# A change to a kernel

A Trainium2 kernel in raw Bass. Each change is traced through the code before it is run; then its result is given, and at the end why.

## The inputs

From the reference program:

~~~python
kernel_name = 'mk_prb_d1_jaxref_r8_384e9b'
_drawn_inputs = setup_inputs
def setup_inputs(seed: int=0):
    np.random.seed(seed)
    _w = jnp.asarray
    def _L0_attn_setup():
        import math
        import jax, jax.numpy as jnp
        import numpy as np
        B, N, D = (4, 512, 128)
        H, M = (16, 64)
        HD = D // H
        EPS = 1e-06
        def favor_features(data, proj):
            hd = data.shape[-1]
            m = proj.shape[0]
            dn = data / math.sqrt(hd)
            norm_sq = 0.5 * jnp.sum(dn * dn, axis=-1, keepdims=True)
            comb = jnp.einsum('bhnd,md->bhnm', dn, proj) - norm_sq
            comb = comb - jnp.max(comb, axis=-1, keepdims=True)
            return jnp.exp(comb) / math.sqrt(m) + EPS
        key = jax.random.key(seed)
        ks = jax.random.split(key, 6)
        x = jax.random.normal(ks[0], (B, N, D), dtype=jnp.float32)
        qkv_w = jax.random.normal(ks[1], (3 * D, D), dtype=jnp.float32) * (1.0 / math.sqrt(D))
        qkv_b = jnp.zeros((3 * D,), dtype=jnp.float32)
        proj_w = jax.random.normal(ks[2], (D, D), dtype=jnp.float32) * (1.0 / math.sqrt(D))
        proj_b = jnp.zeros((D,), dtype=jnp.float32)
        pm = jax.random.normal(ks[3], (M, HD), dtype=jnp.float32)
        pm = pm / jnp.linalg.norm(pm, axis=-1, keepdims=True)
        return {'x': x, 'qkv_w': qkv_w, 'qkv_b': qkv_b, 'proj_w': proj_w, 'proj_b': proj_b, 'projection_matrix': pm}
    _L0_attn_in = _L0_attn_setup()
    def _L0_ffn_setup():
        import jax, jax.numpy as jnp
        import numpy as np
        E = 8
        D = 128
        H = 256
        TOP_K = 2
        key = jax.random.key(seed)
        k_x, k_g, k_w1, k_w2 = jax.random.split(key, 4)
        B, S = (4, 256)
        inp = {'input': jax.random.normal(k_x, (B, S, D), dtype=jnp.float32), 'Wg': jax.random.normal(k_g, (D, E), dtype=jnp.float32) * 0.02, 'W1': jax.random.normal(k_w1, (E, D, H), dtype=jnp.float32) * 0.02, 'b1': jnp.zeros((E, H), dtype=jnp.float32), 'W2': jax.random.normal(k_w2, (E, H, D), dtype=jnp.float32) * 0.02, 'b2': jnp.zeros((E, D), dtype=jnp.float32)}
        return inp
    _L0_ffn_in = _L0_ffn_setup()
    _d = {'L0_attn_x': _L0_attn_in['x'], 'L0_attn_qkv_w': _L0_attn_in['qkv_w'], 'L0_attn_qkv_b': _L0_attn_in['qkv_b'], 'L0_attn_proj_w': _L0_attn_in['proj_w'], 'L0_attn_proj_b': _L0_attn_in['proj_b'], 'L0_attn_projection_matrix': _L0_attn_in['projection_matrix'], 'L0_ffn_Wg': _L0_ffn_in['Wg'], 'L0_ffn_W1': _L0_ffn_in['W1'], 'L0_ffn_b1': _L0_ffn_in['b1'], 'L0_ffn_W2': _L0_ffn_in['W2'], 'L0_ffn_b2': _L0_ffn_in['b2']}
    _x0 = _d['L0_attn_x']
    _d['L0_attn_x'] = jax.random.normal(jax.random.fold_in(jax.random.key(seed), 1), (8, 1024, 128), dtype=_x0.dtype)
    del _x0
    return _d
def setup_inputs(seed=0):
    import zlib
    import numpy as np
    out = dict(_drawn_inputs(seed))
    spreads = {'L0_attn_qkv_b': (0.0, 0.1),
     'L0_attn_proj_b': (0.0, 0.1),
     'L0_ffn_b1': (0.0, 0.538),
     'L0_ffn_b2': (0.0, 0.1)}
    factors = {'L0_attn_projection_matrix': 8.0}
    for name, (base, spread) in spreads.items():
        noise = np.random.default_rng([zlib.crc32(name.encode()), seed]).standard_normal(out[name].shape)
        drawn = base * np.exp(spread * noise) if base else spread * noise
        out[name] = jnp.asarray(drawn.astype(out[name].dtype))
    for name, factor in factors.items():
        out[name] = (out[name] * factor).astype(out[name].dtype)
    return out
~~~

## The kernel

This version passes the check below. Parts that the changes do not touch are left out, as marked.

~~~python
import concourse.bass as bass
from concourse import mybir
from collections import namedtuple
from contextlib import ExitStack
F32 = mybir.dt.float32
F16 = mybir.dt.float16
I32 = mybir.dt.int32
U32 = mybir.dt.uint32
ALU = mybir.AluOpType
ACT = mybir.ActivationFunctionType
AX = mybir.AxisListType
def favor_moe_block(nc, x, wk2, wq2, wvg, bk2, bq2, bv, wp, bp, feat, sel, split, ident, w1, b1, w2, b2, lanes, tile_no, below, ones, out):
    NB, S, D = x.shape
    P = 128
    BT = 4
    BW = BT * P
    NBLK = NB * S // BW
    PER = S // BW
# ... lines 19 to 25 left out
    UN = NH * BT
# ... lines 27 to 33 left out
    TILES = NB * S * K // TR + E - 1
    REGION = NB * S + TR
# ... lines 36 to 46 left out
    with ExitStack() as ctx:
# ... lines 48 to 74 left out
        acc = sb("acc", [P, NBLK, BW])
        xnT_all = sb("xnT_all", [P, NBLK, BW])
        top_all = sb("top_all", [P, K, NBLK * BT])
        scores = sb("scores", [P, K, NBLK * BT])
        slots_all = sb("slots_all", [P, NBLK, K * BT])
        y_slots = sb("y_slots", [P, NBLK, K * BT], U32)
        kv_all = sb("kv_all", [P, NB, NP, 2, 2 * C], F16)
        xb = sb("xb", [P, PER, BT, D])
        xn = sb("xn", [P, PER, BT, D])
        stat, mv = sb("stat", [P, BT, 6]), sb("mv", [P, BT, 2])
        veps, rstd = sb("veps", [P, BT]), sb("rstd", [P, BT])
        xnT = sb("xnT", [P, PER, BW])
        part_hi = sb("part_hi", [P, NH, BW], F16)
        stack = sb("stack", [P, PER, NH, BW], F16)
        v32 = sb("v32", [P, 2, 2 * P])
        v16 = sb("v16", [P, PER, BT, NP, 2, 2 * C], F16)
        NE = 8
        e_hi = sb("e_hi", [P, NE, FW], F16)
        e_32 = sb("e_32", [P, NE, FW])
        e_lo = sb("e_lo", [P, NE, FW], F16)
        NM = 4
        mx = sb("mx", [P, NM, HH])
        mx16 = sb("mx16", [P, NM, P], F16)
        mxT = sb("mxT", [P, 2, P], F16)
        mxT_q = sb("mxT_q", [P, PER, NH, BW], F16)
        kv_low, kv32 = sb("kv_low", [P, NP, 2 * C]), sb("kv32", [P, NP, 2 * C])
        kv_now = sb("kv_now", [P, NP, 2, 2 * C], F16)
        den = sb("den", [P, 2, 2, H])
        attn = sb("attn", [P, BT, D])
        attnT = sb("attnT", [P, BW])
        res = sb("res", [P, PER, BW])
        lg = sb("lg", [P, PER, BT, E])
        lg2, tmp2, tmp, key = sb("lg2", [P, BT, E]), sb("tmp2", [P, BT, E]), sb("tmp", [P, K, BT, E]), sb("key", [P, BT])
        one = sb("one", [P, K, BT, E])
        chosen = sb("chosen", [P, BT + 1, E], F16)
        rank = sb("rank", [P, PER, BT + 1, E])
        slot32, slot = sb("slot32", [P, K * BT]), sb("slot", [P, PER, K * BT], U32)
        cnt, steps_of, over = sb("cnt", [P, E]), sb("steps_of", [P, E]), sb("over", [P, E])
        tab = sb("tab", [P, 2 * 72 + E], I32)
        NX = 4
        x_tile = sb("x_tile", [P, NX, TT, D])
        xt_hi, xt_lo = sb("xt_hi", [P, 2, TR], F16), sb("xt_lo", [P, 2, TR], F16)
        hid = [sb("hid0", [P, 2, TR]), sb("hid1", [P, 2, TR])]
        y_tile = sb("y_tile", [P, NX, TT, D])
        y_got = sb("y_got", [P, PER, K * BT, D])
        moe = xb[:, 0]
        x_rows = nc.dram_tensor("x_rows", [ROWS, D], F32, kind="Internal").ap()
        y_rows = nc.dram_tensor("y_rows", [TILES * TR, D], F32, kind="Internal").ap()
        bank = [ctx.enter_context(nc.psum_tensor(f"bank{n}", [P, 512], F32)) for n in range(8)]
        block = ctx.enter_context(nc.Block())
        w_in, s_const, pow_const = sem("w_in"), sem("s_const"), sem("pow_const")
        x_in = [sem(f"x_in{k}") for k in range(PER)]
        stats_done, rstd_done, xn_ready, acc_ready = sem("stats_done"), sem("rstd_done"), sem("xn_ready"), sem("acc_ready")
        xT_done, xT_kept, kT_done, khi_done, kst_ready = sem("xT_done"), sem("xT_kept"), sem("kT_done"), sem("khi_done"), sem("kst_ready")
        v_done, v_taken, vhi_done, vlo_done = sem("v_done"), sem("v_taken"), sem("vhi_done"), sem("vlo_done")
        feat_done, mx_ready, mxT_done, mxT_ready, shifted = sem("feat_done"), sem("mx_ready"), sem("mxT_done"), sem("mxT_ready"), sem("shifted")
        exp_done, dp_free, elo_ready, e_free = sem("exp_done"), sem("dp_free"), sem("elo_ready"), sem("e_free")
        kvlow_done, kv_taken, kvhi_done, kv_split = sem("kvlow_done"), sem("kv_taken"), sem("kvhi_done"), sem("kv_split")
        dve_step = sem("dve_step")
        ln_step, mx_step, qmx_step, nrm_step, mxh_step, qmxh_step = [sem(n) for n in ("ln_step", "mx_step", "qmx_step", "nrm_step", "mxh_step", "qmxh_step")]
        act_step = sem("act_step")
        routed, e2_done = sem("routed"), sem("e2_done")
        choice_step, chosen_ready, rank_done, rank_ready, scattered = sem("choice_step"), sem("chosen_ready"), sem("rank_done"), sem("rank_ready"), [sem(f"scattered{k}") for k in range(PER)]
        tab_ready, zeroed = sem("tab_ready"), sem("zeroed")
        tile_in, y_stored = [sem(f"tile_in{n}") for n in range(4)], [sem(f"y_stored{n}") for n in range(4)]
        tile_turned, thi_done, tlo_done = sem("tile_turned"), sem("thi_done"), sem("tlo_done")
        z_done, h_ready = [sem("z0_done"), sem("z1_done")], [sem("h0_ready"), sem("h1_ready")]
        y_done, y_kept, whi_done, w_ready = sem("y_done"), sem("y_kept"), sem("whi_done"), sem("w_ready")
        slots_kept, y_slots_ready, slot_step, slot_part, slot_ready, gathered, moe_half, moe_ready = sem("slots_kept"), sem("y_slots_ready"), sem("slot_step"), sem("slot_part"), sem("slot_ready"), [sem(f"gathered{k}") for k in range(PER)], sem("moe_half"), sem("moe_ready")
        qT_done, qhi_done, qst_ready = sem("qT_done"), sem("qhi_done"), sem("qst_ready")
        qf_done, qmx_ready, qmxT_done, qmxT_ready = sem("qf_done"), sem("qmx_ready"), sem("qmxT_done"), sem("qmxT_ready")
        qs_done, qexp_done, qlo_ready, qe_free, qs_free = sem("qs_done"), sem("qexp_done"), sem("qlo_ready"), sem("qe_free"), sem("qs_free")
        kv_now_ready, attn_ready, aT_done, aT_ready, proj_done, res_ready = (
            sem("kv_now_ready"), sem("attn_ready"), sem("aT_done"), sem("aT_ready"), sem("proj_done"), sem("res_ready"))
        out_done = [sem(f"out_done{k}") for k in range(PER)]
        dp = bank[0:4]
        xk, vb, mt, kvb = bank[4], bank[5], bank[6], bank[7]
        mt16 = mt[:, 0:64].bitcast(F16)
        kv_ps = kvb[:, 0:NP * 4 * C].rearrange("p (n s c) -> p n s c", n=NP, s=2)
        tm, fm, ob = bank[0:2], bank[2:4], bank[4:6]
        qb = bank[7]
        rank_ps = vb[:, 2 * (D + E):2 * (D + E) + (BT + 1) * E]
        xt_ps, z_ps, y_ps = bank[0:2], [bank[2:4], bank[6:8]], bank[4:6]
        def turned(b, s):
# ... lines 159 to 165 stand in the diff
        Q1_STEP, AT_STEP, PROJ_STEP, Q0_STEP = 0, 4, 5, 6
        WAITS_W = 16 * 20
        def load_weights(eng):
            for dst, src in ((wk_sb[:], wk2), (wvg_sb[:], wvg), (bk_sb[:], bk2), (low_rows[:], split),
                             (feat_sb[:], feat), (sel_sb[:], sel), (ident_sb[:], ident), (bv_sb[:], bv),
                             (bp_sb[:], bp), (wq_sb[:], wq2), (bq_sb[:], bq2), (wp_sb[:], wp),
                             (w1_sb[:], w1), (b1_sb[:], b1), (w2_sb[:], w2), (b2_sb[:], b2), (lanes_sb[:], lanes),
                             (tile_no_sb[:], tile_no), (below_sb[:], below), (ones_sb[:], ones)):
                eng.dma_start(dst, src).then_inc(w_in, 16)
        Block = namedtuple("Block", "n k batch")
        def after(b, ahead=1):
            for _ in range(ahead):
                b = Block(b.n + 1, (b.k + 1) % PER, b.batch + 1 if b.k == PER - 1 else b.batch)
            return None if type(b.n) is int and b.n >= NBLK else b
        def over_blocks(eng, body, ahead):
            body(Block(0, 0, 0))
            pairs = (NBLK - 1 - ahead) // PER
            with eng.Fori(0, pairs) as i:
                body(Block(PER * i + 1, 1, i))
                body(Block(PER * i + 2, 0, i + 1))
            for n in range(PER * pairs + 1, NBLK):
                body(Block(n, n % PER, n // PER))
        def step_of(b, s, lag, units):
            u = s - lag
            if u >= 0:
                return b, u
            if type(b.n) is int and b.n == 0:
                return None
            return Block(b.n - 1, (b.k + 1) % PER, b.batch if b.k else b.batch - 1), u + units
        ONE = 1
        from_one = [kv_taken, mxT_ready, kv_split, attn_ready, aT_done, res_ready] + out_done
        Tile = namedtuple("Tile", "n g i")
        def tile(n):
            return Tile(n, n // NX, n % NX)
        def later(j, by):
            if type(j.n) is int:
                return tile(j.n + by) if j.n + by < TILES else None
            return Tile(j.n + by, j.g + (j.i + by) // NX, (j.i + by) % NX)
        def over_tiles(eng, body, ahead):
            groups = (TILES - ahead) // NX
            for n in range(NX):
                body(tile(n))
            with eng.Fori(1, groups) as g:
                for i in range(NX):
                    body(Tile(NX * g + i, g, i))
            for n in range(NX * groups, TILES):
                body(tile(n))
        def expert_of(eng, j):
            return eng.value_load(tab[0:1, bass.ds(j.n, 1)], min_val=0, max_val=E - 1)
        def row_of(eng, j):
            return eng.value_load(tab[0:1, bass.ds(j.n + 72, 1)], min_val=0, max_val=ROWS - TR)
        @block.sync
        def _(sp):
            for s in from_one:
                nc.sync.sem_inc(s, ONE)
            for k in range(PER):
                sp.dma_start(xb[:, k], xv[:, k]).then_inc(x_in[k], 16)
            load_weights(sp)
            sp.wait_ge(s_const, 2)
            for n in range(SPARE // P):
                sp.dma_start(x_rows[E * REGION + n * P:E * REGION + (n + 1) * P], zeros[:]).then_inc(zeroed, 16)
            with sp.Fori(1, NB) as i:
                for k in range(PER):
                    sp.wait_ge(xn_ready, PER * i + k - PER + 1)
                    sp.wait_ge(acc_ready, PER * i + k - PER + 1)
                    sp.dma_start(xb[:, k], xv[:, bass.ds(PER * i + k, 1)].rearrange("p o t d -> p (o t) d")).then_inc(x_in[k], 16)
            sp.wait_ge(tab_ready, 1)
            for e in range(E):
                row = sp.value_load(tab[0:1, 144 + e:145 + e], min_val=0, max_val=ROWS - TR)
                for t in range(TT):
                    sp.dma_start(x_rows[bass.ds(row + t * P, P)], zeros[:]).then_inc(zeroed, 16)
            sp.wait_ge(zeroed, 16 * (SPARE // P + E * TT))
            for k in range(PER):
                sp.wait_ge(scattered[k], 16 * K * BT * NB)
            def rows(ap, row):
                return ap[bass.ds(row, TR)].rearrange("(t p) d -> p t d", p=P)
            def load_tile(j):
                row = row_of(sp, j)
# ... lines 244 to 254 left out
            with sp.Fori(0, NB) as i:
                for k in range(PER):
                    sp.wait_ge(res_ready, ONE + PER * i + k + 1)
                    sp.dma_start(ov[:, bass.ds(PER * i + k, 1)].rearrange("p o t d -> p (o t) d"),
                                 res[:, k].rearrange("p (t d) -> p t d", t=BT)).then_inc(out_done[k], 16)
            for k in range(PER):
                sp.wait_ge(out_done[k], ONE + 16 * NB)
        @block.gpsimd
        def _(pool):
            nc.gpsimd.memset(half_pow[:], -0.5).then_inc(pow_const, 1)
            pool.wait_ge(pow_const, 1)
            pool.wait_ge(s_const, 2)
            pool.wait_ge(w_in, WAITS_W)
            def rstds(b):
                pool.wait_ge(stats_done, b.n + 1)
                nc.gpsimd.tensor_tensor(out=rstd[:], in0=veps[:], in1=half_pow[:], op=ALU.pow).then_inc(rstd_done, 1)
            def residual(b):
                pool.wait_ge(x_in[b.k], 16 * b.batch + 16)
                nc.gpsimd.tensor_tensor(out=acc[:, bass.ds(b.n, 1)].rearrange("p o (t d) -> p (o t) d", d=D), in0=xb[:, b.k],
                                        in1=bp_sb[:].unsqueeze(1).to_broadcast([P, BT, D]), op=ALU.add).then_inc(acc_ready, 1)
            def values_low(b, j):
                pool.wait_ge(vhi_done, 2 * b.n + j + 1)
                d = v16[:, b.k, 2 * j:2 * j + 2].rearrange("p t n s (h c) -> p (t n) s h c", h=2)
                nc.gpsimd.tensor_tensor(out=d[:, :, 1, :, 0:HD], in0=v32[:, j].rearrange("p (n h c) -> p n h c", h=2, c=HD),
                                        in1=d[:, :, 0, :, 0:HD], op=ALU.subtract).then_inc(vlo_done, 1)
            def dispatch(b):
                pool.wait_ge(slot_ready, b.n + 1)
                nc.gpsimd.tensor_copy(slots_all[:, bass.ds(b.n, 1)].rearrange("p o n -> p (o n)"), slot[:, b.k]).then_inc(slots_kept, 1)
                for t in range(BT):
                    for r in range(K):
                        pool.indirect_dma_start(x_rows[:, :], bass.IndirectOffsetOnAxis(ap=slot[:, b.k, r * BT + t:r * BT + t + 1], axis=0),
                                                xn[:, b.k, t], None).then_inc(scattered[b.k], 16)
            def body(b):
                nb = after(b)
                if nb:
                    rstds(nb)
                    residual(nb)
                dispatch(b)
                if nb:
                    for j in range(2):
                        values_low(nb, j)
            z = Block(0, 0, 0)
            rstds(z)
            residual(z)
            for j in range(2):
                values_low(z, j)
            over_blocks(pool, body, 1)
            for n in range(NX):
                pool.wait_ge(y_stored[n], 16 * len(range(n, TILES, NX)))
            def slots_of(b):
                nc.gpsimd.tensor_copy(slot[:, b.k], y_slots[:, bass.ds(b.n, 1)].rearrange("p o n -> p (o n)")).then_inc(slot_step, 1)
            def gather(b):
                pool.wait_ge(slot_step, b.n + 1)
                if not (type(b.n) is int and b.n < 2):
                    pool.wait_ge(moe_ready, b.n - 1)
                if after(b):
                    if not (type(b.n) is int and b.n == 0):
                        pool.wait_ge(gathered[1 - b.k], 16 * K * BT * after(b).batch)
                    slots_of(after(b))
                for n in range(K * BT):
                    pool.indirect_dma_start(y_got[:, b.k, n], None, y_rows[:, :],
                                            bass.IndirectOffsetOnAxis(ap=slot[:, b.k, n:n + 1], axis=0)).then_inc(gathered[b.k], 16)
            pool.wait_ge(y_slots_ready, 1)
            slots_of(z)
            over_blocks(pool, gather, 1)
        @block.scalar
        def _(act):
            nc.scalar.sem_inc(dp_free, 4)
            act.wait_ge(w_in, WAITS_W)
            act.wait_ge(s_const, 2)
            def keep_xT(b):
                act.wait_ge(xT_done, b.n + 1)
                nc.scalar.activation(xnT[:, b.k], xk[:, :], ACT.Copy)
                nc.scalar.activation(xnT_all[:, bass.ds(b.n, 1)].rearrange("p o n -> p (o n)"), xk[:, :], ACT.Copy).then_inc(xT_kept, 1)
            def keys_high(b, a):
                act.wait_ge(kT_done, NH * b.n + a + 1)
                nc.scalar.activation(part_hi[:, a], xk[:, :], ACT.Identity, scale=low_rows[:, 0:1],
                                     bias=bk_low[:, a:a + 1]).then_inc(khi_done, 1)
            def values_high(b, j):
                act.wait_ge(v_taken, 2 * b.n + j + 1)
# ... lines 335 to 343 stand in the diff
                nc.scalar.activation(e_32[:, u % NE], dp[u % 4][:, :], ACT.Exp, bias=lift_sb[:, 0:1])\
                    .then_inc(dp_free, 1)
            def batch_high(batch):
                act.wait_ge(e_free, NE + UN * PER * (batch + 1))
                nc.scalar.activation(kv_low[:], kv_ps[:, :, 1, :], ACT.Copy, scale=KV_SCALE).then_inc(kvlow_done, 1)
                act.wait_ge(kv_taken, ONE + batch + 1)
                kd = kv_all[:, bass.ds(batch, 1)].rearrange("p o n s c -> p (o n) s c")
                for g in range(2):
                    r, c = slice(64 * g, 64 * g + 64), slice(C * g, C * g + C)
                    nc.scalar.activation(kd[r, :, 0, c], kv32[r, :, c], ACT.Copy).then_inc(kvhi_done, 1)
            def body(b):
                nb = after(b)
# ... lines 356 to 361 stand in the diff
                        keep_xT(nb)
                    if nb and s == KT_STEP:
                        keys_high(nb, 0)
                    if nb and s == KT_STEP + 1:
                        keys_high(nb, 1)
                        values_high(nb, 0)
                        values_high(nb, 1)
            keep_xT(Block(0, 0, 0))
            keys_high(Block(0, 0, 0), 0)
            keys_high(Block(0, 0, 0), 1)
# ... lines 372 to 379 stand in the diff
            nc.scalar.sem_inc(qs_free, 2)
            def queries_high(b, a):
                act.wait_ge(qT_done, NH * b.n + a + 1)
                nc.scalar.activation(part_hi[:, a], qb[:, :], ACT.Identity, scale=low_rows[:, 0:1],
                                     bias=bq_low[:, a:a + 1]).then_inc(qhi_done, 1)
            def keep_max(b, u):
                act.wait_ge(qmxT_done, UN * b.n + u + 1)
                a, t = divmod(u, BT)
                nc.scalar.activation(mxT_q[:, b.k, a, t * P:(t + 1) * P], mt16, ACT.Copy).then_inc(qmxT_ready, 1)
            def query_exps(b, j):
                act.wait_ge(qs_done, NP * b.n + j + 1)
                act.wait_ge(qe_free, NP * b.n + j + 1)
                nc.scalar.activation(e_hi[:, j % NE], fm[j % 2][:, :], ACT.Exp, bias=lift_sb[:, 0:1])
                nc.scalar.activation(e_32[:, j % NE], fm[j % 2][:, :], ACT.Exp, bias=lift_sb[:, 0:1])\
                    .then_inc(qs_free, 1)
            def keep_aT(b):
                act.wait_ge(aT_done, ONE + b.n + 1)
                nc.scalar.activation(attnT[:], qb[:, :], ACT.Copy).then_inc(aT_ready, 1)
            def qbody(b):
                nb, nnb = after(b), after(b, 2)
                for s in range(NP):
                    if nb and s == Q1_STEP:
                        queries_high(nb, 1)
                    query_exps(b, s)
                    if at := turned(b, s):
                        keep_max(*at)
                    if s == AT_STEP and step_of(b, s, UN, UN):
                        keep_aT(step_of(b, s, UN, UN)[0])
                    if nnb and s == Q0_STEP:
                        queries_high(nnb, 0)
            z = Block(0, 0, 0)
            queries_high(z, 0)
            queries_high(z, 1)
            for u in range(UN):
                keep_max(z, u)
            queries_high(after(z), 0)
            nc.scalar.activation(w1_hi[:], w1_sb[:], ACT.Copy, scale=W_SCALE).then_inc(whi_done, 1)
            nc.scalar.activation(b1_sb[:], b1_sb[:], ACT.Copy, scale=W_SCALE)
            nc.scalar.activation(w2_sb[:], w2_sb[:], ACT.Copy, scale=1 / W_SCALE).then_inc(w_ready, 1)
            act.wait_ge(w_ready, 2)
            def tile_high(j):
                act.wait_ge(tile_turned, j.n + 1)
                if type(j.n) is not int or j.n >= 2:
                    act.wait_ge(z_done[1], j.n - 1)
                nc.scalar.activation(xt_hi[:, j.i % 2], xt_ps[j.i % 2][:, 0:TR], ACT.Copy).then_inc(thi_done, 1)
            def hidden_first(j):
                e = expert_of(act, j)
                act.wait_ge(z_done[0], j.n + 1)
                if type(j.n) is not int or j.n >= 2:
                    act.wait_ge(y_done, j.n - 1)
                nc.scalar.activation(hid[0][:, j.i % 2], z_ps[0][j.i % 2][:, 0:TR], ACT.Relu,
                                     bias=b1_sb[:, bass.ds(HC * e, 1)]).then_inc(h_ready[0], 1)
            def tile_body(j):
                if later(j, 2):
                    tile_high(later(j, 2))
                if later(j, 1):
                    hidden_first(later(j, 1))
            tile_high(tile(0))
            tile_high(tile(1))
            hidden_first(tile(0))
            over_tiles(act, tile_body, 2)
            over_blocks(act, qbody, 2)
            keep_aT(Block(NBLK - 1, PER - 1, NB - 1))
        @block.vector
        def _(dve):
            steps = [0]
            nc.vector.memset(lift_sb[:], LIFT_BIAS)
            nc.vector.memset(mx16[:], 0.0)
            nc.vector.memset(kv_all[:], 0.0)
            nc.vector.memset(zeros[:], 0.0)
            nc.vector.memset(chosen[:], 0.0)
            nc.vector.memset(v16[:, :, :, :, 1], 0.0)
            nc.vector.memset(v16[:, :, :, :, 0], 1.0).then_inc(s_const, 1)
            dve.wait_ge(w_in, WAITS_W)
            nc.vector.tensor_copy(ident16[:], ident_sb[:])
            nc.vector.tensor_scalar(out=rank[:, PER - 1, BT], in0=lanes_sb[:], scalar1=-float(REGION), scalar2=float(E * REGION),
                                    op0=ALU.mult, op1=ALU.add)
# ... lines 457 to 464 left out
            def stats(b):
                dve.wait_ge(x_in[b.k], 16 * b.batch + 16)
# ... lines 467 to 480 left out
            def normalise(b):
                dve.wait_ge(rstd_done, b.n + 1)
                if not (type(b.n) is int and b.n < 2):
                    dve.wait_ge(scattered[b.k], 16 * K * BT * b.batch)
# ... lines 485 to 513 left out
                nc.vector.scalar_tensor_tensor(out=e_lo[:, u % NE], in0=e_32[:, u % NE], scalar=FEAT_EPS, in1=e_hi[:, u % NE],
                                               op0=ALU.add, op1=ALU.subtract).then_inc(ready, 1)
            def key_low(b, u):
                low_part(u, dp_free, 4 + UN * b.n + u + 1, elo_ready)
            def batch_low(batch):
                dve.wait_ge(kv_split, ONE + 2 * batch)
                dve.wait_ge(kvlow_done, batch + 1)
                nc.vector.scalar_tensor_tensor(out=kv32[:], in0=kv_ps[:, :, 0, :], scalar=KV_SCALE, in1=kv_low[:],
                                               op0=ALU.mult, op1=ALU.add).then_inc(kv_taken, 1)
                kd = kv_all[:, bass.ds(batch, 1)].rearrange("p o n s c -> p (o n) s c")
                dve.wait_ge(kvhi_done, 2 * batch + 2)
                for g in range(2):
                    r, c = slice(64 * g, 64 * g + 64), slice(C * g, C * g + C)
                    nc.vector.tensor_tensor(out=kd[r, :, 1, c], in0=kv32[r, :, c], in1=kd[r, :, 0, c],
                                            op=ALU.subtract).then_inc(kv_split, 1)
            bc = lambda v: v.unsqueeze(2).to_broadcast([P, BT, E])
            lanes_bc = lanes_sb[:].unsqueeze(1).to_broadcast([P, BT, E])
            CHOOSE = 12
            def choose(b, n):
                r, part = divmod(n, 6)
                if n == 0:
                    dve.wait_ge(v_taken, 2 * b.n + 2)
                else:
                    dve.wait_ge(choice_step, (CHOOSE - 1) * b.n + n)
                if n == 4 and not (type(b.n) is int and b.n == 0):
                    dve.wait_ge(slot_ready, b.n)
                src = lg2[:] if r else lg[:, b.k]
                if part == 0:
                    op = nc.vector.tensor_reduce(out=top_all[:, r, bass.ds(BT * b.n, BT)], in_=src, axis=AX.X, op=ALU.max)
                elif part == 1:
                    op = nc.vector.tensor_tensor(out=tmp2[:], in0=src, in1=bc(top_all[:, r, bass.ds(BT * b.n, BT)]), op=ALU.is_equal)
                elif part == 2:
                    op = nc.vector.tensor_tensor(out=tmp2[:], in0=tmp2[:], in1=lanes_bc, op=ALU.mult)
                elif part == 3:
                    op = nc.vector.tensor_reduce(out=key[:], in_=tmp2[:], axis=AX.X, op=ALU.max)
                elif part == 4:
                    op = nc.vector.tensor_tensor(out=one[:, r], in0=lanes_bc, in1=bc(key[:]), op=ALU.is_equal)
                elif r == 0:
                    op = nc.vector.scalar_tensor_tensor(out=lg2[:], in0=one[:, 0], scalar=-3e38, in1=src, op0=ALU.mult, op1=ALU.add)
                else:
                    op = nc.vector.tensor_tensor(out=chosen[:, 0:BT], in0=one[:, 0], in1=one[:, 1], op=ALU.add)
                op.then_inc(chosen_ready if n == CHOOSE - 1 else choice_step, 1)
            def ranks(b):
                dve.wait_ge(rank_done, b.n + 1)
                nc.vector.tensor_tensor(out=rank[:, b.k], in0=rank_ps.rearrange("p (t e) -> p t e", e=E),
                                        in1=rank[:, 1 - b.k, BT].unsqueeze(1).to_broadcast([P, BT + 1, E]), op=ALU.add).then_inc(rank_ready, 1)
            def slots(b, part):
                if part == 0:
                    dve.wait_ge(rank_ready, b.n + 1)
                    nc.vector.tensor_tensor(out=tmp[:], in0=one[:], in1=rank[:, b.k, 0:BT].unsqueeze(1).to_broadcast([P, K, BT, E]),
                                            op=ALU.mult).then_inc(slot_part, 1)
                elif part == 1:
                    dve.wait_ge(slot_part, 2 * b.n + 1)
                    nc.vector.tensor_reduce(out=slot32[:], in_=tmp[:].rearrange("p r t e -> p (r t) e"), axis=AX.X,
                                            op=ALU.add).then_inc(slot_part, 1)
                else:
                    dve.wait_ge(slot_part, 2 * b.n + 2)
                    if not (type(b.n) is int and b.n < 2):
                        dve.wait_ge(scattered[b.k], 16 * K * BT * b.batch)
                    nc.vector.tensor_copy(slot[:, b.k], slot32[:]).then_inc(slot_ready, 1)
            kown = (mx_step, mxh_step)
            def body(b):
                nb = after(b)
                for s in range(UN):
                    if nb and s == 1:
                        stats_seen(nb)
                    maximum(dp[s % 4], feat_done, b, s, kown)
                    if 3 * s < CHOOSE:
                        choose(b, 3 * s)
                    if at := step_of(b, s, 1, UN):
                        max_low(*at, kown, mx_ready)
                    if 3 * s < CHOOSE:
                        choose(b, 3 * s + 1)
                    if at := step_of(b, s, LOW_LAG, UN):
                        key_low(*at)
                    if 3 * s < CHOOSE:
                        choose(b, 3 * s + 2)
# ... lines 591 to 596 stand in the diff
                        means(nb)
                    if nb and s == 2:
                        variance(nb)
                    if nb and s == 3:
                        normalise(nb)
                    if s == RANK_STEP + 1:
                        ranks(b)
                    if s == RANK_STEP + 2:
                        slots(b, 1)
                    if s == RANK_STEP + 3:
                        slots(b, 2)
                    if nb and s == KT_STEP:
                        kstack(nb, 0)
                    if nb and s == KT_STEP + 1:
# ... lines 611 to 618 stand in the diff
            means(z)
            variance(z)
            normalise(z)
            kstack(z, 0)
            kstack(z, 1)
            values(z, 0)
            values(z, 1)
            over_blocks(dve, body, 1)
            end = Block(NBLK - 1, PER - 1, NB - 1)
            max_low(end, UN - 1, kown, mx_ready)
            for u in range(UN - LOW_LAG, UN):
                key_low(end, u)
            batch_low(NB - 1)
            n = [SETUP]
            def link(ins):
                n[0] += 1
                ins.then_inc(dve_step, 1)
                dve.wait_ge(dve_step, n[0])
            add_up = lambda out, in_: link(nc.vector.tensor_reduce(out=out, in_=in_, axis=AX.X, op=ALU.add))
            tt = lambda out, in0, in1, op: link(nc.vector.tensor_tensor(out=out, in0=in0, in1=in1, op=op))
            ts = lambda out, in0, a, op, b=None, op1=None: link(
                nc.vector.tensor_scalar(out=out, in0=in0, scalar1=a, scalar2=b, op0=op, **({"op1": op1} if op1 else {})))
            flat = e_32[:, 0:4].rearrange("p n w -> p (n w)")
            most = NB * S // TR
            full = flat[:, 0:E * most].rearrange("p (e k) -> p e k", k=most)
            sums = flat[:, 0:E * E].rearrange("p (o e) -> p o e", e=E)
            past = flat[:, 0:TILES * E].rearrange("p (j e) -> p j e", e=E)
            skips = flat[:, TILES * E:2 * TILES * E].rearrange("p (j e) -> p j e", e=E)
            first = flat[:, 2 * TILES * E:2 * TILES * E + TILES]
            rows = flat[:, 2 * TILES * E + TILES:2 * TILES * E + 2 * TILES]
            ends = rank[:, (NBLK - 1) % PER, BT]
            dve.wait_ge(elo_ready, NBLK * UN)
            dve.wait_ge(rank_ready, NBLK)
            nc.vector.tensor_copy(tab[:, 144:144 + E], ends)
            ts(cnt[:], lanes_sb[:], float(REGION), ALU.mult, -float(E * REGION), ALU.add)
            tt(cnt[:], cnt[:], ends, ALU.add)
            ts(cnt[:], cnt[:], 1.0 / TR, ALU.mult)
            tt(full, cnt[:].unsqueeze(2).to_broadcast([P, E, most]),
               tile_no_sb[:, 0:most].unsqueeze(1).to_broadcast([P, E, most]), ALU.is_gt)
            add_up(steps_of[:], full)
            tt(sums, lanes_sb[:].unsqueeze(1).to_broadcast([P, E, E]), lanes_sb[:].unsqueeze(2).to_broadcast([P, E, E]), ALU.is_ge)
            tt(sums, sums, steps_of[:].unsqueeze(1).to_broadcast([P, E, E]), ALU.mult)
            add_up(over[:], sums)
            ts(steps_of[:], steps_of[:], -float(TR), ALU.mult, float(REGION), ALU.add)
            tt(past, tile_no_sb[:].unsqueeze(2).to_broadcast([P, TILES, E]), over[:].unsqueeze(1).to_broadcast([P, TILES, E]), ALU.is_ge)
            tt(skips, past, steps_of[:].unsqueeze(1).to_broadcast([P, TILES, E]), ALU.mult)
            add_up(first, past)
            ts(tab[:, 0:TILES], first, float(E - 1), ALU.min)
            add_up(rows, skips)
            nc.vector.scalar_tensor_tensor(out=tab[:, 72:72 + TILES], in0=tile_no_sb[:], scalar=float(TR), in1=rows,
                                           op0=ALU.mult, op1=ALU.add).then_inc(tab_ready, 1)
            NS = NBLK * BT * K
            where = slots_all[:].rearrange("p b n -> p (b n)")
            starts = rank[:, 0, BT]
            after_start = flat[:, 0:NS * (E - 1)].rearrange("p (n e) -> p n e", e=E - 1)
            skipped = flat[:, NS * (E - 1):NS * E]
            dve.wait_ge(slots_kept, NBLK)
            ts(starts, lanes_sb[:], -float(REGION), ALU.mult, float(E * REGION), ALU.add)
            tt(after_start, where.unsqueeze(2).to_broadcast([P, NS, E - 1]), starts[:, 1:E].unsqueeze(1).to_broadcast([P, NS, E - 1]), ALU.is_ge)
            tt(after_start, after_start, steps_of[:, 0:E - 1].unsqueeze(1).to_broadcast([P, NS, E - 1]), ALU.mult)
            add_up(skipped, after_start)
            nc.vector.tensor_tensor(out=y_slots[:].rearrange("p b n -> p (b n)"), in0=where, in1=skipped, op=ALU.subtract).then_inc(y_slots_ready, 1)
            nc.vector.tensor_tensor(out=scores[:, 0], in0=top_all[:, 1], in1=top_all[:, 0], op=ALU.subtract).then_inc(routed, 1)
            dve.wait_ge(e2_done, 1)
            ts(scores[:, 0], scores[:, 1], 1.0, ALU.add)
            link(nc.vector.reciprocal(scores[:, 0], scores[:, 0]))
            tt(scores[:, 1], scores[:, 1], scores[:, 0], ALU.mult)
            def qstack(b, a):
                dve.wait_ge(qhi_done, NH * b.n + a + 1)
                nc.vector.scalar_tensor_tensor(out=stack[:, b.k, a], in0=qb[:, :], scalar=bq_sb[:, a:a + 1], in1=part_hi[:, a],
                                               op0=ALU.add, op1=ALU.subtract).then_inc(qst_ready, 1)
            def query_low(b, j):
                low_part(j, qs_free, 2 + NP * b.n + j + 1, qlo_ready)
            def kv_of(b):
                dve.wait_ge(qe_free, NE + NP * b.n)
                nc.vector.tensor_copy(kv_now[:].rearrange("p n s c -> p (n s c)"),
                                      kv_all[:, bass.ds(b.batch, 1)].rearrange("p o n s c -> p (o n s c)")).then_inc(kv_now_ready, 1)
# ... lines 696 to 711 left out
            def residual(b):
                dve.wait_ge(proj_done, b.n + 1)
                dve.wait_ge(out_done[b.k], ONE + 16 * b.batch)
# ... lines 715 to 717 left out
            def experts(b, r):
                if r == 0:
                    dve.wait_ge(gathered[b.k], 16 * K * BT * (b.batch + 1))
# ... lines 721 to 730 left out
            def qbody(b):
                nb, nnb = after(b), after(b, 2)
                before = step_of(b, 0, UN, UN)
                before = before[0] if before else None
                for s in range(NP):
# ... lines 736 to 743 left out
                    if at := step_of(b, s, QLOW_LAG, NP):
                        query_low(*at)
# ... lines 746 to 761 left out
            z = Block(0, 0, 0)
            dve.wait_ge(kv_split, ONE + 2 * NB)
# ... lines 764 to 805 left out
            end = Block(NBLK - 1, PER - 1, NB - 1)
            query_low(end, NP - 1)
            denominators(end)
            reciprocals(end)
            divide(end)
            experts(end, 0)
            experts(end, 1)
            residual(end)
        @block.tensor
        def _(pe):
# ... lines 816 to 857 left out
            def kv(b, u):
# ... lines 859 to 862 left out
                if b.k == 0 and u == 0:
                    pe.wait_ge(kv_taken, ONE + b.batch)
# ... lines 865 to 881 left out
            def body(b):
                nb = after(b)
                for s in range(UN):
# ... lines 885 to 887 left out
                    if at := step_of(b, s, TURN_LAG, UN):
                        turn_max(*at)
                    if at := step_of(b, s, KV_LAG, UN):
                        kv(*at)
                    if at := step_of(b, s, TURN_LAG, UN):
                        shift(*at)
# ... lines 894 to 902 left out
            z = Block(0, 0, 0)
# ... lines 904 to 909 left out
            end = Block(NBLK - 1, PER - 1, NB - 1)
            for u in range(UN - TURN_LAG, UN):
                turn_max(end, u)
                shift(end, u)
            for u in range(UN - KV_LAG, UN):
                kv(end, u)
            nc.tensor.sem_inc(qe_free, NE)
            pe.wait_ge(dp_free, 4 + UN * NBLK)
            pe.wait_ge(kv_split, ONE + 2 * NB)
# ... lines 919 to 947 left out
            def weigh(b, j):
                pe.wait_ge(qlo_ready, NP * b.n + j + 1)
                if j == 0:
                    pe.wait_ge(attn_ready, ONE + b.n)
                    if b.k == 0:
                        pe.wait_ge(kv_now_ready, b.batch + 1)
# ... lines 954 to 974 left out
            def qbody(b):
                nb, nnb = after(b), after(b, 2)
                before = step_of(b, 0, UN, UN)
                before = before[0] if before else None
                for s in range(NP):
# ... lines 980 to 984 left out
                    if at := turned(b, s):
                        qturn(*at)
                    if at := step_of(b, s, OUT_LAG, NP):
                        weigh(*at)
# ... lines 989 to 994 left out
            z = Block(0, 0, 0)
# ... lines 996 to 1043 left out
            end = Block(NBLK - 1, PER - 1, NB - 1)
            for j in range(NP - OUT_LAG, NP):
                weigh(end, j)
            turn_attn(end)
            project(end)
_SHAPES = dict(D=128, H=16, M=64, E=8, HF=256)
def kernel(L0_attn_x, L0_attn_qkv_w, L0_attn_qkv_b, L0_attn_proj_w, L0_attn_proj_b, L0_attn_projection_matrix,
# ... lines 1051 to 1054 left out
    D, H, M, E, HF = (_SHAPES[k] for k in ("D", "H", "M", "E", "HF"))
# ... lines 1056 to 1103 left out
~~~

## The check

Each version is built for the chip and then run in the instruction-level simulator with its race detector on. The run must end, and the outputs must be finite and agree with the reference within bounds. A version can fail by a data race, a semaphore race, a deadlock, NaN or inf, wrong values, a read of memory that it has not written, or a refusal by the build. The simulator fills memory that was never written with NaN and refuses most reads of bytes that still belong to an earlier tile.

## Change 1, to the kernel above

~~~diff
--- before.py
+++ after.py
@@ -159,7 +159,7 @@
             if s >= QTURN_LAG:
                 return (after(b), s - QTURN_LAG) if after(b) else None
             return None if type(b.n) is int and b.n == 0 else (b, s - QTURN_LAG + UN)
-        TURN_LAG, EXP_LAG, LOW_LAG, KV_LAG = 2, 2, 4, 5
+        TURN_LAG, EXP_LAG, LOW_LAG, KV_LAG = 2, 3, 5, 6
         XT_STEP, KT_STEP = 4, 6
         RANK_STEP = 4
         QTURN_LAG, QLOW_LAG, OUT_LAG = 2, 1, 3
@@ -335,9 +335,10 @@
                 d = v16[:, b.k, 2 * j:2 * j + 2].rearrange("p t n s (h c) -> p (t n) s h c", h=2)
                 nc.scalar.activation(d[:, :, 0, :, 0:HD], v32[:, j].rearrange("p (n h c) -> p n h c", h=2, c=HD),
                                      ACT.Copy).then_inc(vhi_done, 1)
-            def key_exps(b, u):
+            def keep_key_max(b, u):
                 act.wait_ge(mxT_done, UN * b.n + u + 1)
                 nc.scalar.activation(mxT[:, u % 2], mt16, ACT.Copy).then_inc(mxT_ready, 1)
+            def key_exps(b, u):
                 act.wait_ge(shifted, UN * b.n + u + 1)
                 act.wait_ge(e_free, UN * b.n + u + 1)
                 nc.scalar.activation(e_hi[:, u % NE], dp[u % 4][:, :], ACT.Exp, bias=lift_sb[:, 0:1])
@@ -356,6 +357,8 @@
                 for s in range(UN):
                     if s == KV_LAG and (at := step_of(b, s, KV_LAG + 1, UN)) and b.k == 0:
                         batch_high(at[0].batch)
+                    if at := step_of(b, s, TURN_LAG, UN):
+                        keep_key_max(*at)
                     if at := step_of(b, s, EXP_LAG, UN):
                         key_exps(*at)
                     if nb and s == XT_STEP:
@@ -372,8 +375,11 @@
             values_high(Block(0, 0, 0), 0)
             values_high(Block(0, 0, 0), 1)
             over_blocks(act, body, 1)
+            end = Block(NBLK - 1, PER - 1, NB - 1)
             for s in range(EXP_LAG):
-                key_exps(Block(NBLK - 1, PER - 1, NB - 1), UN - EXP_LAG + s)
+                if s < TURN_LAG:
+                    keep_key_max(end, UN - TURN_LAG + s)
+                key_exps(end, UN - EXP_LAG + s)
             batch_high(NB - 1)
             act.wait_ge(routed, 1)
             nc.scalar.activation(scores[:, 1], scores[:, 0], ACT.Exp).then_inc(e2_done, 1)
@@ -591,6 +597,8 @@
                     if s == RANK_STEP + 2:
                         slots(b, 0)
                     max_high(b, s, kown)
+                    if s == KV_LAG and (at := step_of(b, s, KV_LAG + 1, UN)) and b.k == 0:
+                        batch_low(at[0].batch)
                     if nb and s == 0:
                         stats(nb)
                     if nb and s == 1:
@@ -611,8 +619,6 @@
                         kstack(nb, 1)
                         values(nb, 0)
                         values(nb, 1)
-                    if s == KV_LAG and (at := step_of(b, s, KV_LAG + 1, UN)) and b.k == 0:
-                        batch_low(at[0].batch)
             z = Block(0, 0, 0)
             stats(z)
             stats_seen(z)
~~~

### Trace

1. Hunks in order.
 - Lags: EXP_LAG 2→3, LOW_LAG 4→5, KV_LAG 5→6; TURN_LAG stays 2. These touch dp banks 0-3, e_hi/e_32/e_lo, kvb and v16.
 - `key_exps` is split; `keep_key_max` takes the mt16→mxT copy and `mxT_ready`.
 - The scalar body calls `keep_key_max` at lag 2, before `key_exps` at lag 3.
 - The scalar tail runs three trips, with keeps on the first two.
 - In the vector body `batch_low` moves from the end of the step to just after `max_high`.

2. Sizes. S=1024 and BW=512 give PER=2 and NBLK=16. With BT=4 and FW equal to a bank of 512 columns (8 heads of 64), NH=2 and UN=8. `over_blocks` runs block 0, seven pairs for 1..14, then 15. No buffer changes shape.

3. Is mxT, with two slots, overwritten too early? `keep_key_max(u)` writes slot u%2, last read by shift(u-2). Scalar order at step s is keep(s-2), then exps(s-3). So before keep(u) at step u+2 stands exps(u-2) at step u+1, with `act.wait_ge(shifted, UN * b.n + u + 1)` for u-2. Middle trip u=5: exps(3) has waited for shift(3), the reader of slot 1. Two slots are just enough.

4. Bank mt: turn_max(u+1) overwrites what keep(u) reads. The pe code issues turn(u), shift(u), turn(u+1). The waits inside `shift` and `turn_max` are left out. `mxT_ready` keeps its counts and its one increment per unit, so any such wait names the same unit as before. The read sits on the same engine before that increment.

5. dp banks: can four still cycle? features(s) needs bank s%4 freed by exps(s-4), now at scalar step s-1, ahead of it. Those need shift(s-4) from pe step s-2. At scalar step s-1, keep(s-3) comes first and needs turn(s-3) at pe step s-1, which precedes features(s). No cycle; the spare distance is one step.

6. e buffers, NE=8. exps(u) waits for `e_free` at 8n+u+1, meaning kv(u-8) if the initial credit is NE, as `NE + UN * PER * (batch + 1)` confirms. kv(u-8) is issued at pe step u-2 and exps(u) at u+3. key_low(u) at vector step u+5 finds exps(u) at step u+3; kv(u) at step u+6 finds elo from step u+5. e_lo reuse is covered through `dp_free`, whose exps already waited for `e_free`.

7. Batch hand-over. Block 2, s=6: `step_of(b, 6, 7, 8)` gives block 1, u=7. Its kv(7) is issued at pe step 5, after key_low(7) at vector step 4. `batch_high(0)` waits for e_free 8+16=24, increments kvlow_done, then waits for `kv_taken`.
 Vector step 6 before `batch_low`: maximum(6) needs features(6), which heads pe step 6 and needs exps(2) from scalar step 5; key_low(1) needs exps(1) from step 4. Both are available. pe kv(block 2, 0) waits for `kv_taken` 2, which follows.

8. KT_STEP is also 6. Does kstack hang? Scalar issues `keys_high(nb, 0)` after batch_high, which needs kv_taken. With batch_low after kstack this would be a cycle, but the moved lines place batch_low before `kstack(nb, 0)`. batch_low then waits for kvhi_done 2, which batch_high supplies without anything further. Closed by the move.

9. PSUM bank 7: scalar reads it after e_free, vector after `kvlow_done`, pe writes again after `kv_taken`. kv32 and kv_low keep their waits.

10. v16: values_high(nb) at step 7 overwrites the slot read by kv of block b-1, whose unit 7 now runs at pe step 5. e_free at exps(4) proves only unit 4. The chain is v_taken from `values`, behind pe's value matmul. Its step is left out; the scalar order (keys, then values at 7) puts it after keep_xT at 4. The Trainium skill's tensor engine page says matmuls start and complete in program order, so a value matmul at the steps the consumers suggest follows kv(7).

11. mx16: max_high(s) overwrites slot s%4, read by turn_max(s-4). `feat_done` for s follows turn_max(s-3) on pe, which completes in order. TURN_LAG is unchanged.

12. Tail. In-loop the last step gives keep(5), exps(4). Tail: keep(6), exps(5); keep(7), exps(6); exps(7). keep(7) follows exps(5), so shift(5) is finished. pe runs turn/shift 6 and 7, then kv 2..7; vector in-loop reached key_low(2), its tail does 3..7. Every count totals 8 per block. Step 7 of block 15: nb is None and k=1, so batch 7 is left to the explicit end calls.

13. Block 0: step_of returns None for s below each lag, on all engines alike. Counts match.

14. No fault is found. The riskiest access is keep(u) into mxT[u%2], closed by the `shifted` wait in exps(u-2); next is the batch hand-over at step 6, closed by the moved `batch_low`. The hidden value-matmul step leaves some doubt. The forecast is a pass.

Verdict before the run: it passes the check (chance of passing: 88 in 100).

### Result

The version passed the check.

## Why change 1 passed

A near version deadlocked:

~~~text
DeadlockException: Deadlock detected!
simulate(): machine quiescent with 24 timeline(s) still parked — deadlock:
  core 0 I-107: parked on SemWait { wait: SyncWait { sync_type: semaphore, id: 107, ant_name: Some("xn_ready"), wait_mode: sem_ge_reg, wait_value: None, wait_reg: Some("SP_tmp_104") }, receive_overhead_ns: 0 }
  core 0 I-2582: parked on SemWait { wait: SyncWait { sync_type: semaphore, id: 112, ant_name: Some("khi_done"), wait_mode: sem_ge_reg, wait_value: None, wait_reg: Some("DVE_tmp_2445") }, receive_overhead_ns: 7 }
[cut]
~~~

From that version to this one:

~~~diff
--- before.py
+++ after.py
@@ -598,4 +598,6 @@
                         slots(b, 0)
                     max_high(b, s, kown)
+                    if s == KV_LAG and (at := step_of(b, s, KV_LAG + 1, UN)) and b.k == 0:
+                        batch_low(at[0].batch)
                     if nb and s == 0:
                         stats(nb)
@@ -618,6 +620,4 @@
                         values(nb, 0)
                         values(nb, 1)
-                    if s == KV_LAG and (at := step_of(b, s, KV_LAG + 1, UN)) and b.k == 0:
-                        batch_low(at[0].batch)
             z = Block(0, 0, 0)
             stats(z)
~~~

The easiest place to break was the batch hand-over at step 6 of each even block from block 2 on. Raising `KV_LAG` to 6 puts it on the same step as `KT_STEP` = 6. On the scalar queue `batch_high` precedes `keys_high(nb, 0)` and stops at `act.wait_ge(kv_taken, ONE + batch + 1)`, which only `batch_low` meets. This version issues `batch_low(at[0].batch)` right after `max_high`, ahead of `kstack(nb, 0)`, so `kv_taken` arrives, scalar goes on, and its keys follow.

The near version issued `batch_low` after `kstack`. There vector waits in `kstack` for `khi_done`, which `keys_high` would raise, while scalar sits in `batch_high` waiting for `kv_taken`. The message shows the vector half: I-2582 parked on `khi_done` with a `DVE_tmp` register. The scalar half is likely, because the printed part of the message does not show it. SP's wait on `xn_ready` is likely a consequence.

In the starting kernel the same late position was safe: `KV_LAG` was 5, so `batch_low` ran at step 5, before `kstack` at step 6. The rule comes from the code: each queue is followed in order, and no wait may stand ahead of the instruction that lets its setter proceed.

The trace in hindsight. Step 8 decided it: it named the cycle "With batch_low after kstack", and the near version's run confirms that. Steps 7 and 8 supply the counts, which recount correctly: `e_free` 8 + 16 = 24, `kvhi_done` 2, and `kv_taken` 2 before the next batch's first kv.

Steps 4, 5, 10 and 11 rest partly on left-out lines: the waits in `turn_max` and `shift`, and where the tensor queue places features and values. The pass settles those doubts for the simulated run only; behaviour on a chip is not run.

To carry over. When a changed lag puts a two-engine hand-over on the same step as another exchange between those engines, list both queues' order within that step and check that neither waits for something the other issues later.
